# A change to a kernel

A Trainium2 kernel in raw Bass. Each change is traced through the code before it is run; then its result is given, and at the end why.

## The inputs

The reference program's inputs, by name, type and shape:

~~~text
x: float32 [32, 128, 32, 32]
L0_conv_gamma: float32 [128]
L0_conv_beta: float32 [128]
L0_conv_w_in: float32 [256, 128]
L0_conv_b_in: float32 [256]
L0_conv_w_ih: float32 [512, 256]
L0_conv_b_ih: float32 [512]
L0_conv_w_hh: float32 [512, 512]
L0_conv_b_hh: float32 [512]
L0_conv_w_out: float32 [128, 512]
L0_conv_b_out: float32 [128]
L0_ffn_router_w: float32 [128, 8]
L0_ffn_router_b: float32 [8]
L0_ffn_expert_w: float32 [8, 128, 128]
L0_ffn_expert_b: float32 [8, 128]
L1_conv_kernel: float32 [128, 9, 1, 128]
L1_conv_bias: float32 [128]
L1_ffn_W: float32 [128, 128]
L1_ffn_V: float32 [128, 128]
L1_ffn_gamma: float32 [128]
L1_ffn_beta: float32 [128]
~~~

## The kernel

This version passes the check below. Parts that the changes do not touch are left out, as marked.

~~~python
import concourse.bass as bass
from concourse import mybir
from contextlib import ExitStack
F32R = mybir.dt.float32r
F32 = mybir.dt.float32
BF16 = mybir.dt.bfloat16
U32 = mybir.dt.uint32
ALU = mybir.AluOpType
ACT = mybir.ActivationFunctionType
B, C, HH, WW = 32, 128, 32, 32
L = HH * WW
STEPS = 4
TOK = STEPS * B
GROUPS = L // STEPS
PER_ROW = WW // STEPS
IMGS = B // PER_ROW
RIN, RH = 256, 512
KI, KH = RIN // 128, RH // 128
NE = 8
TAPS, PAD = 9, 4
EPS_C, EPS_T, EPS_BN = 1e-6, 1e-5, 1e-5
LAG = dict(z=0, rnn=1, moe=2, put=3, conv=PER_ROW + 3, ln=PER_ROW + 4, wx=PER_ROW + 5)
def stages_in(slot):
    return frozenset(s for s, lag in LAG.items() if 0 <= slot - lag < GROUPS)
def segments():
    pairs = (GROUPS + max(LAG.values()) + 1) // 2
    kind = [(stages_in(2 * p), stages_in(2 * p + 1), stages_in(2 * p + 2)) for p in range(pairs)]
    out = []
    for p in range(pairs):
        if out and kind[p] == kind[out[-1][0]]:
            out[-1][1] += 1
        else:
            out.append([p, 1])
    return [tuple(x) for x in out]
def metaformer(nc, x, w_inT, b_in, w_ihT, b_ih, w_hhT, b_hh, w_outT, b_out, gamma0, beta0,
               router_w, router_b, expert_w, expert_b, conv_w, conv_b, ffn_w, ffn_vT, gamma1, beta1,
               lt_rows, out):
    ctx = ExitStack()
    with ctx:
        def sb(name, shape, dt=F32):
            return ctx.enter_context(nc.sbuf_tensor(name, shape, dt))
        def sem(name):
            return ctx.enter_context(nc.semaphore(name))
        X = sb("X", [128, B, L])
        XR = sb("XR", [128, 2, L])
        LROW = sb("LROW", [128, 2, WW, B])
        CI = sb("CI", [128, 2, B, WW])
        Y = sb("Y", [128, B, WW])
        WHH = sb("WHH", [128, KH, RH])
        WIH = sb("WIH", [128, KI, RH])
        WIN = sb("WIN", [128, RIN])
        WINS = sb("WINS", [128, RIN])
        WOUT = sb("WOUT", [128, KH, C])
        EWH, EWL = (sb(n, [128, NE * C], F32R) for n in ("EWH", "EWL"))
        RW = sb("RW", [128, NE])
        CW = sb("CW", [128, TAPS * C])
        FW = sb("FW", [128, C])
        FWT = sb("FWT", [128, C])
        VT = sb("VT", [128, C])
        EB = sb("EB", [NE, C])
        RB = sb("RB", [128, NE])
        BIN = sb("BIN", [128, KI])
        ZB = sb("ZB", [128, KI])
        BOUT = sb("BOUT", [128, 1])
        CB = sb("CB", [128, 1])
        G0, B0, G1, B1 = (sb(n, [128, 1]) for n in ("G0", "B0", "G1", "B1"))
        BX = sb("BX", [3 * KH, 128], BF16)
        SEL = sb("SEL", [3 * KH, KH * B], BF16)
        IDRW = sb("IDRW", [128, 128 + NE])
        IDN, RWC = IDRW[:, 0:128], IDRW[:, 128:128 + NE]
        STX = sb("STX", [128, 2, 4, 6])
        MVX = sb("MVX", [128, 4, 4, 2])
        VX, MX0, RX, NX = (sb(n, [128, 4, 4]) for n in ("VX", "MX0", "RX", "NX"))
        IOTA = sb("IOTA", [128, NE])
        NHALF = sb("NHALF", [128, 4])
        WXS = sb("WXS", [128, GROUPS // 2, 6])
# ... lines 77 to 81 left out
        XIN = sb("XIN", [128, 2, TOK])
        TH = sb("TH", [128, KI, TOK])
        INP = sb("INP", [128, 2, KI, TOK])
        HTOK = sb("HTOK", [128, 128])
        H = sb("H", [128, 2, KH, STEPS, B])
        TC = sb("TC", [128, TOK])
        TCH, TCL = (sb(n, [128, TOK], F32R) for n in ("TCH", "TCL"))
        ACC = sb("ACC", [128, C])
        ACC2 = sb("ACC2", [128, C])
        XLT = sb("XLT", [128, C])
        LTOK = sb("LTOK", [128, C])
        T3C = sb("T3C", [128, TOK])
        LC = sb("LC", [128, TOK])
        CC = sb("CC", [128, IMGS, WW + 2 * PAD])
        GP = sb("GP", [128, 128])
        GR = sb("GR", [128, NE])
        GA = sb("GA", [128, NE])
        GB = sb("GB", [128, NE])
        GT = sb("GT", [NE, TOK])
        LG = sb("LG", [128, NE])
        MX = sb("MX", [128, 8])
        IX = sb("IX", [128, 8], U32)
        IXF = sb("IXF", [128, 8])
        EX, DN, G_1, G_2 = (sb(n, [128, 1]) for n in ("EX", "DN", "G_1", "G_2"))
        ST1, ST2, ST3 = (sb(n, [128, 6]) for n in ("ST1", "ST2", "ST3"))
        MV1, MV2, MV3 = (sb(n, [128, 2]) for n in ("MV1", "MV2", "MV3"))
        V1, V2, V3, V0, V4 = (sb(n, [128, 1]) for n in ("V1", "V2", "V3", "V0", "V4"))
        R1, R2, R3 = (sb(n, [128, 1]) for n in ("R1", "R2", "R3"))
        bank = [ctx.enter_context(nc.psum_tensor(f"bank{i}", [128, 512], F32)) for i in range(8)]
        bPRE = bank[0:2]
        EPS_BANKS = [bank[2], bank[3]]
        bZ, bC, bT, bM = bank[4], bank[5], bank[6], bank[7]
        WXSF = WXS[:, :, :].rearrange("p t s -> p (t s)")
        BRA = WXSF[0:1, 0:RH]
        BRB = INP[0:1, :, :, :].rearrange("p a k n -> p (a k n)")
        BHI = WXSF[0:1, 512:768].bitcast(BF16)
        BMID = XIN[0:1, :, :].rearrange("p a n -> p (a n)").bitcast(BF16)
        CEN = HTOK
        BLO = TH[0:1, :, :].rearrange("p k n -> p (k n)").bitcast(BF16)
        STAT0 = H[:, 0, :, :, :].rearrange("p k s b -> p (k s b)")[:, 0:64 * 6].rearrange("p (t s) -> p t s", s=6)
        FWS, FWST = T3C, LC
        XS = CI[:, :, :, :].rearrange("p a b w -> p (a b w)").rearrange("p (u n) -> p u n", u=4)
        XT = LROW[:, :, :, :].rearrange("p a w b -> p (a w b)").rearrange("p (u n) -> p u n", u=4)
        EWRAW = Y[:, :, :].rearrange("p b w -> p (b w)")
        XF = X[:, :, :].rearrange("p b l -> p (b l)")
        YS = Y[:, :, :].rearrange("p b w -> p (b w)").rearrange("p (w b) -> p w b", w=WW)
        x_ld = [sem(f"x_ld{i}") for i in range(4)]
        w_ld = sem("w_ld")
        b3_ld = sem("b3_ld")
        consts = sem("consts")
        pool_own, dve_own = sem("pool_own"), sem("dve_own")
        (tin_ps, mvx_ready, rx_ready, xt_ready, tout_ps, x_ready, norm_done, ewc_ps, ewc_sb, mv0_ready, r0_ready, zb_ps, sh0_ready,
         zb_ready, ys_zero, fwt_ps, fwt_sb) = (sem(n) for n in (
             "tin_ps", "mvx_ready", "rx_ready", "xt_ready", "tout_ps", "x_ready", "norm_done", "ewc_ps", "ewc_sb", "mv0_ready", "r0_ready",
             "zb_ps", "sh0_ready", "zb_ready", "ys_zero", "fwt_ps", "fwt_sb"))
        b_split, b_rows = sem("b_split"), sem("b_rows")
        (xin_ready, z_ps, th_ready, inp_ready, pre_ready, tanh_done, ht_ps, h_sb, o_ps, tc_ready, t1_ps, moe_ps,
         mv1_ready, r1_ready, mx_ready, e_ready, g_ready, gt_ps, gt_sb, acc_ps, acc_sb, comb_done, mv2_ready,
         r2_ready, xlt_ready, t23_ps, xl_sb, cc_ready, conv_ps, y_ready, t3c_ready, t4_ps, mv3_ready, r3_ready,
         l_tok, t5_ps, lc_sb, wx_ps, wxs, lrow, spilled, xr_ld) = (sem(n) for n in (
             "xin_ready", "z_ps", "th_ready", "inp_ready", "pre_ready", "tanh_done", "ht_ps", "h_sb", "o_ps", "tc_ready", "t1_ps",
             "moe_ps", "mv1_ready", "r1_ready", "mx_ready", "e_ready", "g_ready", "gt_ps", "gt_sb",
             "acc_ps", "acc_sb", "comb_done", "mv2_ready", "r2_ready", "xlt_ready", "t23_ps", "xl_sb", "cc_ready",
             "conv_ps", "y_ready", "t3c_ready", "t4_ps", "mv3_ready", "r3_ready", "l_tok", "t5_ps", "lc_sb",
             "wx_ps", "wxs", "lrow", "spilled", "xr_ld"))
        (mv4_ready, r4_ready, fws_ready, fwst_ps, fwst_sb, lr_ld, wx2_ps, pre2, y2, added, stored) = (
            sem(n) for n in ("mv4_ready", "r4_ready", "fws_ready", "fwst_ps", "fwst_sb", "lr_ld", "wx2_ps", "pre2",
                             "y2", "added", "stored"))
        stx, mv_own = sem("stx"), sem("mv_own")
        tch_ready, tcl_ready = sem("tch_ready"), sem("tcl_ready")
        (pv1, pv2, pv3, x3_ready, comb, st1, st2, st3, lg, gate, gr_ready, px1, px2) = (sem(n) for n in (
            "pv1", "pv2", "pv3", "x3_ready", "comb", "st1", "st2", "st3", "lg", "gate", "gr_ready", "px1", "px2"))
        SEGS = segments()
        WARM = (512, 512, 384)
        ZERO = INP[:, 0, :, :].rearrange("p k n -> p (k n)").bitcast(BF16)
        weights = [(WHH[:, :, :], w_hhT), (WIH[:, :, :], w_ihT), (WIN[:, :], w_inT), (WOUT[:, :, :], w_outT),
                   (EWRAW, expert_w), (RW[:, :], router_w), (CW[:, :], conv_w), (FW[:, :], ffn_w), (VT[:, :], ffn_vT),
                   (EB[:, :], expert_b), (BIN[:, :], b_in), (BOUT[:, :], b_out), (CB[:, :], conv_b),
                   (G0[:, :], gamma0), (B0[:, :], beta0), (G1[:, :], gamma1), (B1[:, :], beta1),
                   (BRA, b_ih), (BRB, b_hh), (RB[:, :], router_b.partition_broadcast(128))]
        W_LD = 16 * len(weights)
        sp_waits, pool_waits, dve_waits = sem("sp_waits"), sem("pool_waits"), sem("dve_waits")
        def wait_first(eng, s, value, count):
            eng.wait_ge(s, value)
            eng.sem_inc(count, 1)
        block = ctx.enter_context(nc.Block())
        def run(body):
            def over(eng):
                for p0, n in SEGS:
                    def pair(p, base):
                        for s in (0, 1):
                            body(p * 2 + s, s, stages_in(base + s), stages_in(base + s + 1))
                    if n == 1:
                        pair(p0, 2 * p0)
                    else:
                        with eng.Fori(p0, p0 + n) as p:
                            pair(p, 2 * p0)
            return over
        CHUNKS = B * L // 512
        def skewed(eng, first, second, lag):
            for t in range(8):
                first(t, t % 4)
                if t >= lag:
                    second(t - lag, (t - lag) % 4)
            with eng.Fori(2, CHUNKS // 4) as k:
                for u in range(4):
                    first(k * 4 + u, u)
                    second(k * 4 + (u - lag), (u - lag) % 4)
            for t in range(CHUNKS - lag, CHUNKS):
                second(t, t % 4)
        @block.sync
        def _(sp):
            def x_chunk(k, u, first=False):
                if not first:
                    wait_first(sp, tin_ps, (k - 1) * 4 + u + 1, sp_waits)
                sp.dma_start(XS[:, u, :], x[bass.ds((k & 15) * 2 + u // 2, 1), :, 512 * (u % 2):512 * (u % 2) + 512
                                            ].rearrange("b c l -> (b c) l")).then_inc(x_ld[u], 16)
            for u in range(4):
                x_chunk(0, u, first=True)
            with sp.Fori(1, 16) as k:
                for u in range(4):
                    x_chunk(k, u)
            def some_row(r):
                return r & (HH - 1)
            def xr_load(r):
                wait_first(sp, xr_ld, 16 * r, sp_waits)
                sp.dma_start(xr_row(r), x_row(r)).then_inc(xr_ld, 16)
            def xr_row(r):
                return XR[:, bass.ds(r & 1, 1), :].rearrange("p a (b w) -> p (a b) w", b=B)
            def x_row(r):
                return x[:, :, bass.ds(some_row(r) * WW, WW)].rearrange("b c w -> c b w")
            def spill(r):
                wait_first(sp, lrow, PER_ROW * (r + 1), sp_waits)
                wait_first(sp, spilled, 16 * (r + 2), sp_waits)
                sp.dma_start(lt_rows[bass.ds(some_row(r), 1), :, :].rearrange("r c n -> (r c) n"),
                             LROW[:, bass.ds(r & 1, 1), :, :].rearrange("p a w b -> p (a w b)")).then_inc(spilled, 16)
            for r in range(4):
                if r >= 2:
                    wait_first(sp, tc_ready, PER_ROW * (r - 1), sp_waits)
                xr_load(r)
            with sp.Fori(0, HH - 4) as r:
                spill(r)
                wait_first(sp, tc_ready, PER_ROW * (r + 3), sp_waits)
                xr_load(r + 4)
            def lr_load(r):
                wait_first(sp, lr_ld, 16 * r, sp_waits)
                sp.dma_start(XR[:, bass.ds(r & 1, 1), :].rearrange("p a n -> p (a n)"),
                             lt_rows[bass.ds(some_row(r), 1), :, :].rearrange("r c n -> (r c) n")).then_inc(lr_ld, 16)
            for r in range(HH - 4, HH):
                spill(r)
                if r == HH - 4:
                    wait_first(sp, tc_ready, GROUPS, sp_waits)
                    lr_load(0)
                    lr_load(1)
            wait_first(sp, spilled, 16 * (HH + 2), sp_waits)
            def four_rows(q, loads):
                for u in range(loads):
                    wait_first(sp, wx2_ps, 16 * q + 4 * u + 4, sp_waits)
                    lr_load(q * 4 + u + 2)
                wait_first(sp, added, 8 * q + 8, sp_waits)
                sp.dma_start(out[:, :, bass.ds((q & 7) * 4 * WW, 4 * WW)].rearrange("b c l -> c b l"),
                             X[:, :, bass.ds((q & 7) * 4 * WW, 4 * WW)]).then_inc(stored, 16)
            with sp.Fori(0, HH // 4 - 1) as q:
                four_rows(q, 4)
            four_rows(HH // 4 - 1, 2)
            wait_first(sp, stored, 16 * (HH // 4), sp_waits)
        @block.gpsimd
        def _(pool):
            own = [0]
            def link(ins):
                own[0] += 1
                ins.then_inc(pool_own, 1)
                pool.wait_ge(pool_own, own[0])
# ... lines 255 to 257 left out
            pool.wait_ge(consts, 1)
            nc.gpsimd.tensor_scalar(CEN[:, :], IDN, -1.0 / C, None, ALU.add).then_inc(consts, 1)
            for e in range(NE):
                nc.gpsimd.memset(IOTA[:, e:e + 1], float(e)).then_inc(consts, 1)
# ... lines 262 to 267 left out
            nc.gpsimd.memset(GP[:, :], 0.0).then_inc(consts, 1)
            nc.gpsimd.memset(H[:, 1, :, :, :], 0.0).then_inc(consts, 1)
            link(nc.gpsimd.memset(NHALF[:, :], -0.5))
            def rstd(r, v, mv, eps, ready):
                link(nc.gpsimd.tensor_scalar(v[:, :], mv[:, 1:2], eps, None, ALU.add))
                nc.gpsimd.tensor_tensor(r[:, :], v[:, :], NHALF[:, 0:1], ALU.pow).then_inc(ready, 1)
            with pool.Fori(0, CHUNKS // 4) as k:
                for u in range(4):
                    t = k * 4 + u
                    pool.wait_ge(mvx_ready, t + 1)
                    nc.gpsimd.tensor_tensor(RX[:, u, :], VX[:, u, :], NHALF[:, :], ALU.pow).then_inc(px1, 1)
                    pool.wait_ge(px1, t + 1)
                    nc.gpsimd.tensor_tensor(NX[:, u, :], MX0[:, u, :], RX[:, u, :], ALU.mult).then_inc(rx_ready, 1)
            pool.wait_ge(ewc_sb, 3)
            nc.gpsimd.memset(Y[:, :, :], 0.0).then_inc(ys_zero, 1)
            nc.gpsimd.memset(V3[:, :], 0.0).then_inc(spilled, 16)
            nc.gpsimd.memset(V2[:, :], 0.0).then_inc(spilled, 16)
            pool.wait_ge(mv0_ready, 1)
            rstd(R0, V0, MV0, EPS_BN, r0_ready)
            def gather(i, s):
                nc.gpsimd.tensor_copy(XIN[:, s, :].rearrange("p (s b) -> p s b", s=STEPS),
                                      X[:, :, bass.ds((i & (GROUPS - 1)) * STEPS, STEPS)].rearrange("p b s -> p s b")
                                      ).then_inc(xin_ready, 1)
            pool.wait_ge(norm_done, 64)
            pool.wait_ge(b_rows, 16 * 3 * KH)
            gather(0, 0)
            pool.wait_ge(ys_zero, 1)
            def slot(i, s, on, nxt):
                q, l, n, o = i - LAG["conv"], i - LAG["ln"], i - LAG["put"], i - LAG["moe"]
                if "conv" in on:
                    if "put" in on:
                        pool.wait_ge(xl_sb, n)
                    else:
                        pool.wait_ge(xl_sb, GROUPS)
                    pool.wait_ge(conv_ps, q)
                    pool.wait_ge(y_ready, q)
                    b0 = (q & (PER_ROW - 1)) * IMGS
                    row = (q >> 3) & (HH - 1)
                    nc.gpsimd.tensor_tensor(
                        CC[:, :, PAD:PAD + WW],
                        CI[:, :, :, :].rearrange("p a b w -> p (a b) w")[:, bass.ds((row & 1) * B + b0, IMGS), :],
                        Y[:, bass.ds(b0, IMGS), :], ALU.add).then_inc(cc_ready, 1)
                if "z" in nxt:
                    wait_first(pool, z_ps, i, pool_waits)
                    gather(i + 1, 1 - s)
                if "moe" in on:
                    wait_first(pool, tc_ready, o + 1, pool_waits)
                    nc.gpsimd.tensor_copy(TCH[:, :], TC[:, :]).then_inc(tch_ready, 1)
                    pool.wait_ge(tch_ready, o + 1)
                    nc.gpsimd.tensor_tensor(TCL[:, :], TC[:, :], TCH[:, :], ALU.subtract).then_inc(tcl_ready, 1)
                if "ln" in on:
                    wait_first(pool, mv3_ready, l + 1, pool_waits)
                    nc.gpsimd.tensor_scalar(V3[:, :], MV3[:, 1:2], EPS_T, None, ALU.add).then_inc(pv3, 1)
                    pool.wait_ge(pv3, l + 1)
                    nc.gpsimd.tensor_tensor(R3[:, :], V3[:, :], NHALF[:, 0:1], ALU.pow).then_inc(r3_ready, 1)
                if "put" in on:
                    wait_first(pool, mv2_ready, n + 1, pool_waits)
                    nc.gpsimd.tensor_scalar(V2[:, :], MV2[:, 1:2], EPS_C, None, ALU.add).then_inc(pv2, 1)
                    pool.wait_ge(pv2, n + 1)
                    nc.gpsimd.tensor_tensor(R2[:, :], V2[:, :], NHALF[:, 0:1], ALU.pow).then_inc(r2_ready, 1)
                if "moe" in on:
                    wait_first(pool, mv1_ready, o + 1, pool_waits)
                    nc.gpsimd.tensor_scalar(V1[:, :], MV1[:, 1:2], EPS_T, None, ALU.add).then_inc(pv1, 1)
                    pool.wait_ge(pv1, o + 1)
                    nc.gpsimd.tensor_tensor(R1[:, :], V1[:, :], NHALF[:, 0:1], ALU.pow).then_inc(r1_ready, 1)
                if "conv" in on:
                    pool.wait_ge(y_ready, q + 1)
                    pool.wait_ge(t4_ps, q)
                    b0 = (q & (PER_ROW - 1)) * IMGS
                    row = (q >> 3) & (HH - 1)
                    here = X[:, bass.ds(b0, IMGS), bass.ds(row * WW, WW)]
                    t3 = T3C[:, :].rearrange("p (b w) -> p b w", b=IMGS)
                    nc.gpsimd.tensor_tensor(t3, here, Y[:, bass.ds(b0, IMGS), :], ALU.add).then_inc(t3c_ready, 1)
                    wait_first(pool, t3c_ready, q + 1, pool_waits)
                    nc.gpsimd.tensor_copy(here, t3).then_inc(x3_ready, 1)
                if "ln" in on:
                    pool.wait_ge(lc_sb, l + 1)
                    row = (l >> 3) & (HH - 1)
                    wait_first(pool, spilled, 16 * row + 16, pool_waits)
                    nc.gpsimd.tensor_copy(
                        LROW[:, :, :, :].rearrange("p a w b -> p (a w) b")[
                            :, bass.ds((row & 1) * WW, WW), bass.ds((l & (PER_ROW - 1)) * IMGS, IMGS)],
                        LC[:, :].rearrange("p (b w) -> p w b", b=IMGS)).then_inc(lrow, 1)
            run(slot)(pool)
            pool.wait_ge(x3_ready, GROUPS)
            nc.gpsimd.memset(INP[:, 0, :, :], 0.0)
            nc.gpsimd.memset(YS[:, WW - 1, :], 0.0).then_inc(y2, 1)
            pool.wait_ge(mv4_ready, 1)
            rstd(R4, V4, MV4, EPS_BN, r4_ready)
        @block.scalar
        def _(act):
            for dst, src in weights:
                act.dma_start(dst, src).then_inc(w_ld, 16)
            def normed(t, u):
                act.wait_ge(rx_ready, t + 1)
                for j in range(4):
                    last = nc.scalar.activation(XT[:, u, j * 128:(j + 1) * 128], bank[u][:, j * 128:(j + 1) * 128],
                                                ACT.Identity, scale=RX[:, u, j:j + 1], bias=NX[:, u, j:j + 1])
                last.then_inc(xt_ready, 1)
            def evict(t, u):
                act.wait_ge(tout_ps, t + 1)
                nc.scalar.copy(XF[:, bass.ds((t & (CHUNKS - 1)) * 512, 512)], bank[4 + u][:, :]).then_inc(x_ready, 1)
            skewed(act, normed, evict, 2)
            act.wait_ge(b_split, 1)
            for j in range(KH):
                for part, src in enumerate((BHI, BMID, BLO)):
                    act.dma_start(BX[3 * j + part:3 * j + part + 1, :], src[:, j * 128:(j + 1) * 128]).then_inc(b_rows, 16)
            def slot(i, s, on, nxt):
                g, o, n, q, l = i - 1, i - LAG["moe"], i - LAG["put"], i - LAG["conv"], i - LAG["ln"]
                def step(t):
                    if "rnn" in on:
                        act.wait_ge(pre_ready, STEPS * g + t + 1)
                        nc.scalar.activation(HTOK[:, :], bPRE[t % 2][:, 0:128], ACT.Tanh).then_inc(tanh_done, 1)
                    if t == 0 and "put" in on:
                        act.wait_ge(gt_ps, n + 1)
                        nc.scalar.copy(GT[:, :], bM[0:NE, 256:256 + TOK]).then_inc(gt_sb, 1)
                    if "rnn" in on:
                        act.wait_ge(ht_ps, STEPS * g + t + 1)
                        nc.scalar.copy(H[:, 1 - s, :, t, :], bPRE[t % 2][:, 128:256].rearrange("p (k b) -> p k b", k=KH)
                                       ).then_inc(h_sb, 1)
                step(0)
                if "put" in on:
                    act.wait_ge(acc_ps, n + 1)
                    act.wait_ge(t23_ps, n)
                    nc.scalar.copy(ACC[:, :], bT[:, 0:C]).then_inc(acc_sb, 1)
                if "z" in on:
                    act.wait_ge(z_ps, i + 1)
                    act.wait_ge(inp_ready, i)
                    for k in range(KI):
                        last = nc.scalar.activation(TH[:, k, :], bZ[:, k * TOK:(k + 1) * TOK], ACT.Tanh,
                                                    bias=ZB[:, k:k + 1])
                    last.then_inc(th_ready, 1)
                step(1)
                step(2)
                if "conv" in on:
                    act.wait_ge(conv_ps, q + 1)
                    nc.scalar.activation(Y[:, bass.ds((q & (PER_ROW - 1)) * IMGS, IMGS), :],
                                         bC[:, 0:TOK].rearrange("p (b w) -> p b w", b=IMGS), ACT.Relu,
                                         bias=CB[:, 0:1]).then_inc(y_ready, 1)
                if "moe" in on:
                    act.wait_ge(mx_ready, o + 1)
                    nc.scalar.activation(EX[:, :], MX[:, 0:1], ACT.Exp, scale=-1.0, bias=MX[:, 1:2]).then_inc(e_ready, 1)
                step(3)
                if "put" in on:
                    act.wait_ge(t23_ps, n + 1)
                    nc.scalar.copy(X[:, :, bass.ds((n & (GROUPS - 1)) * STEPS, STEPS)].rearrange("p b s -> p s b"),
                                   bC[:, 0:TOK].rearrange("p (s b) -> p s b", s=STEPS))
                    nc.scalar.copy(
                        CI[:, :, :, :].rearrange("p a b w -> p (a b) w")[
                            :, bass.ds(((n >> 3) & 1) * B, B), bass.ds((n & (PER_ROW - 1)) * STEPS, STEPS)
                        ].rearrange("p b s -> p s b"),
                        bC[:, TOK:2 * TOK].rearrange("p (s b) -> p s b", s=STEPS)).then_inc(xl_sb, 1)
                if "ln" in on:
                    act.wait_ge(t5_ps, l + 1)
                    if "wx" in on:
                        act.wait_ge(wx_ps, l)
                        act.wait_ge(lrow, l)
                    nc.scalar.copy(LC[:, :], bC[:, 2 * C:3 * C]).then_inc(lc_sb, 1)
            run(slot)(act)
            act.wait_ge(fwst_sb, 1)
            def row(r, first=False):
                for w in range(WW):
                    if w % 16 == 15 and not (first and w == 15):
                        act.wait_ge(added, 2 * r + w // 16)
                    act.wait_ge(pre2, WW * r + w + 1)
                    nc.scalar.activation(YS[:, w, :], bank[w // 16][:, (w % 16) * B:(w % 16 + 1) * B], ACT.Sigmoid,
                                         bias=SH1[:, 0:1]).then_inc(y2, 1)
            row(0, first=True)
            with act.Fori(1, HH) as r:
                row(r)
        @block.vector
        def _(dve):
            own = [0]
            def link(ins):
                own[0] += 1
                ins.then_inc(dve_own, 1)
                dve.wait_ge(dve_own, own[0])
# ... lines 445 to 451 left out
            def over_channels(t, u):
# ... lines 453 to 463 left out
                nc.vector.tensor_scalar(MX0[:, u, :], MVX[:, u, :, 0], -1.0, None, ALU.mult)
                nc.vector.tensor_scalar(VX[:, u, :], MVX[:, u, :, 1], EPS_C, None, ALU.add).then_inc(mvx_ready, 1)
            def over_tokens(t, u):
                at = t & (CHUNKS - 1)
                dve.wait_ge(x_ready, t + 1)
                nc.vector.bn_stats(STAT0[:, bass.ds(at, 1), :].rearrange("p t s -> p (t s)"),
                                   XF[:, bass.ds(at * 512, 512)]).then_inc(norm_done, 1)
            for t in range(4):
                over_channels(t, t)
# ... lines 473 to 497 left out
            def slot(i, s, on, nxt):
                o, n, l, w = i - LAG["moe"], i - LAG["put"], i - LAG["ln"], i - LAG["wx"]
                if "moe" in on:
                    dve.wait_ge(o_ps, o + 1)
                    dve.wait_ge(xr_ld, 16 * ((o >> 3) + 1))
                    dve.wait_ge(moe_ps, o)
                    src = XR[:, :, :].rearrange("p a (b w) -> p (a b) w", b=B)[
                        :, bass.ds(((o >> 3) & 1) * B, B), bass.ds((o & (PER_ROW - 1)) * STEPS, STEPS)]
                    nc.vector.scalar_tensor_tensor(
                        TC[:, :].rearrange("p (s b) -> p s b", s=STEPS), bM[:, 0:TOK].rearrange("p (s b) -> p s b", s=STEPS),
                        BOUT[:, 0:1], src.rearrange("p b s -> p s b"), ALU.add, ALU.add).then_inc(tc_ready, 1)
                if "z" in on:
                    dve.wait_ge(th_ready, i + 1)
# ... lines 511 to 515 left out
                def experts(es):
                    for e in es:
                        src = EPS_BANKS[e // 4][:, (e % 4) * C:(e % 4 + 1) * C]
                        acc = (ACC, ACC2)[e % 2]
                        if e >= 2:
                            dve.wait_ge(comb, NE * n + e - 1)
                        if e == 1:
                            ins = nc.vector.tensor_scalar(ACC2[:, :], src, GR[:, 1:2], None, ALU.mult)
                        else:
                            ins = nc.vector.scalar_tensor_tensor(acc[:, :], src, GR[:, e:e + 1], acc[:, :], ALU.mult, ALU.add)
                        ins.then_inc(comb, 1)
# ... lines 527 to 538 left out
                if "put" in on:
                    experts(range(4, NE))
                    dve.wait_ge(comb, NE * n + NE)
                    nc.vector.tensor_tensor(ACC[:, :], ACC[:, :], ACC2[:, :], ALU.add).then_inc(comb_done, 1)
                if "ln" in on:
                    dve.wait_ge(r3_ready, l + 1)
                    nc.vector.tensor_scalar(LTOK[:, :], bT[:, 256:256 + C], MV3[:, 0:1], R3[:, 0:1],
                                            ALU.subtract, ALU.mult).then_inc(l_tok, 1)
                if "put" in on:
                    dve.wait_ge(comb_done, n + 1)
                    nc.vector.bn_stats(ST2[:, :], ACC[:, :]).then_inc(st2, 1)
                    wait_first(dve, st2, n + 1, dve_waits)
                    nc.vector.bn_aggr(MV2[:, :], ST2[:, :]).then_inc(mv2_ready, 1)
# ... lines 552 to 560 left out
                if "moe" in on:
# ... lines 562 to 570 left out
                    nc.vector.tensor_copy(IXF[:, :], IX[:, :])
                    nc.vector.tensor_scalar(DN[:, :], EX[:, :], 1.0, None, ALU.add).then_inc(gate, 1)
                    dve.wait_ge(gate, 5 * o + 2)
                    nc.vector.reciprocal(G_1[:, :], DN[:, :]).then_inc(gate, 1)
# ... lines 575 to 583 left out
                    dve.wait_ge(g_ready, o + 1)
                    nc.vector.tensor_scalar(GR[:, :], GP[:, 0:NE], R1[:, 0:1], None, ALU.mult).then_inc(gr_ready, 1)
                    dve.wait_ge(gr_ready, o + 1)
                if "wx" in on and s != LAG["wx"] % 2:
                    dve.wait_ge(wx_ps, w + 1)
                    nc.vector.bn_stats(WXS[:, bass.ds((w >> 1) & (GROUPS // 2 - 1), 1), :].rearrange("p t s -> p (t s)"),
                                       bZ[:, 256:256 + 2 * TOK]).then_inc(wxs, 1)
            run(slot)(dve)
            dve.wait_ge(wxs, GROUPS // 2)
            nc.vector.bn_aggr(MV4[:, :], WXS[:, :, :].rearrange("p t s -> p (t s)")).then_inc(mv4_ready, 1)
            dve.wait_ge(r4_ready, 1)
            link(nc.vector.tensor_tensor(SC1[:, :], G1[:, :], R4[:, :], ALU.mult))
            nc.vector.tensor_scalar(FWS[:, :], FW[:, :], SC1[:, 0:1], None, ALU.mult).then_inc(fws_ready, 1)
            link(nc.vector.tensor_tensor(TMP1[:, :], MV4[:, 0:1], SC1[:, :], ALU.mult))
            link(nc.vector.tensor_tensor(SH1[:, :], B1[:, :], TMP1[:, :], ALU.subtract))
            dve.wait_ge(fwst_ps, 1)
            nc.vector.tensor_copy(FWST[:, :], bank[7][:, 0:C]).then_inc(fwst_sb, 1)
            with dve.Fori(0, HH) as r:
                for h in range(2):
                    dve.wait_ge(y2, WW * r + 16 * (h + 1) + 1)
                    here = X[:, :, bass.ds((r & (HH - 1)) * WW + 16 * h, 16)]
                    nc.vector.tensor_tensor(here, here, YS[:, 16 * h:16 * h + 16, :].rearrange("p w b -> p b w"),
                                            ALU.add).then_inc(added, 1)
        @block.tensor
        def _(pe):
            mm = nc.tensor.matmul
            pe.wait_ge(consts, 1)
            def tokens(t, u):
                pe.wait_ge(x_ld[u], 16 * (t // 4 + 1) if isinstance(t, int) else 4 * (t - u) + 16)
                if not isinstance(t, int) or t >= 4:
                    pe.wait_ge(xt_ready, t - 3)
                for j in range(4):
                    last = nc.tensor.transpose(bank[u][:, j * 128:(j + 1) * 128], XS[:, u, j * 128:(j + 1) * 128],
                                               IDN)
                last.then_inc(tin_ps, 1)
            def channels(t, u):
                pe.wait_ge(xt_ready, t + 1)
                if not isinstance(t, int) or t >= 4:
                    pe.wait_ge(x_ready, t - 3)
                for j in range(4):
                    last = nc.tensor.transpose(bank[4 + u][:, j * 128:(j + 1) * 128], XT[:, u, j * 128:(j + 1) * 128],
                                               IDN)
                last.then_inc(tout_ps, 1)
            skewed(pe, tokens, channels, 3)
            pe.wait_ge(norm_done, 64)
            pe.wait_ge(w_ld, W_LD)
            pe.wait_ge(consts, 2)
            for h in range(2):
                mm(bank[h][:, :], CEN[:, :], EWRAW[:, 512 * h:512 * h + 512], start=True, stop=True).then_inc(ewc_ps, 1)
            mm(bank[2][:, 0:NE], CEN[:, :], RW[:, :], start=True, stop=True).then_inc(ewc_ps, 1)
            nc.tensor.transpose(bank[3][:, 0:C], FW[:, :], IDN).then_inc(ewc_ps, 1)
            pe.wait_ge(ewc_sb, 4)
# ... lines 636 to 642 left out
            def slot(i, s, on, nxt):
                g, o, n = i - 1, i - LAG["moe"], i - LAG["put"]
                q, l, w = i - LAG["conv"], i - LAG["ln"], i - LAG["wx"]
                def inputs(t, par):
                    pre = bPRE[t % 2]
                    mm(pre[:, 0:128], SEL[:, :], BX[:, :], start=True, stop=False, skip_group_check=True)
                    for k in range(KI):
                        for j in range(KH):
                            mm(pre[B * j:B * j + B, 0:128], INP[:, par, k, t * B:(t + 1) * B],
                               WIH[:, k, j * 128:(j + 1) * 128], start=False, stop=False, skip_group_check=True)
                def step(t):
# ... lines 654 to 668 left out
                    if t == 0 and "put" in on:
                        pe.wait_ge(g_ready, n + 1)
                        nc.tensor.transpose(bM[:, 256:256 + TOK], GP[:, :], IDN).then_inc(gt_ps, 1)
                    if "rnn" in on:
                        pe.wait_ge(tanh_done, STEPS * g + t + 1)
                        nc.tensor.transpose(bPRE[t % 2][:, 128:256], HTOK[:, :], IDN).then_inc(ht_ps, 1)
                step(0)
                if "z" in on:
                    pe.wait_ge(xin_ready, i + 1)
                    if "wx" in on:
                        pe.wait_ge(wxs, w >> 1)
                    for k in range(KI):
                        last = mm(bZ[:, k * TOK:(k + 1) * TOK], WINS[:, k * 128:(k + 1) * 128], XIN[:, s, :],
                                  start=True, stop=True)
                    last.then_inc(z_ps, 1)
                if "put" in on:
                    pe.wait_ge(gt_sb, n + 1)
                    mm(bT[:, 0:C], GT[:, :], EB[:, :], start=False, stop=True, skip_group_check=True).then_inc(acc_ps, 1)
                if "moe" in on:
                    pe.wait_ge(h_sb, STEPS * (o + 1))
# ... lines 689 to 693 left out
                if "ln" in on:
                    if "put" in on:
                        pe.wait_ge(acc_sb, n + 1)
                    pe.wait_ge(t3c_ready, l + 1)
                    nc.tensor.transpose(bT[:, 256:256 + C], T3C[:, :], IDN).then_inc(t4_ps, 1)
                if "conv" in on:
                    pe.wait_ge(cc_ready, q + 1)
                    if "ln" in on:
                        pe.wait_ge(lc_sb, l)
                def expert_part(p):
                    h, k = p // 3, p % 3
                    tok, w4 = ((TCH, EWH), (TCH, EWL), (TCL, EWH))[k]
                    return mm(EPS_BANKS[h][:, :], tok[:, :], w4[:, 512 * h:512 * h + 512], start=(k == 0), stop=(k == 2))
                def taps(a, b):
                    for k in range(a, b):
                        last = mm(bC[:, 0:TOK].rearrange("p (b w) -> p b w", b=IMGS), CW[:, k * C:(k + 1) * C],
                                  CC[:, :, k:k + WW], start=(k == 0), stop=(k == TAPS - 1))
                    return last
# ... lines 712 to 716 left out
                if "moe" in on:
                    pe.wait_ge(tc_ready, o + 1)
                    if "ln" in on:
                        pe.wait_ge(l_tok, l + 1)
                    mm(bT[:, 0:C + NE], TC[:, :], IDRW[:, :], start=True, stop=True, skip_group_check=True
                       ).then_inc(t1_ps, 1)
# ... lines 723 to 730 left out
                if "wx" in on:
                    if "z" in on:
                        pe.wait_ge(inp_ready, i + 1)
                    else:
                        pe.wait_ge(wxs, w >> 1)
                    pe.wait_ge(lc_sb, w + 1)
                    half = TOK * ((s + LAG["wx"]) % 2)
                    mm(bZ[:, 256 + half:256 + half + TOK], FWT[:, :], LC[:, :], start=True, stop=True).then_inc(wx_ps, 1)
                if "ln" in on:
                    if "conv" in on:
                        pe.wait_ge(y_ready, q + 1)
                    pe.wait_ge(l_tok, l + 1)
                    nc.tensor.transpose(bC[:, 2 * C:3 * C], LTOK[:, :], IDN).then_inc(t5_ps, 1)
                if "put" in on:
                    pe.wait_ge(xlt_ready, n + 1)
                    if "conv" in on:
                        pe.wait_ge(y_ready, q + 1)
                    nc.tensor.transpose(bC[:, 0:C], ACC[:, :], IDN)
                    nc.tensor.transpose(bC[:, C:2 * C], XLT[:, :], IDN).then_inc(t23_ps, 1)
            run(slot)(pe)
            pe.wait_ge(fws_ready, 1)
            nc.tensor.transpose(bank[7][:, 0:C], FWS[:, :], IDN).then_inc(fwst_ps, 1)
            pe.wait_ge(fwst_sb, 1)
            def inputs(r, quarter):
                pe.wait_ge(lr_ld, 16 * (r + 1))
                at = 8 * B * (quarter % 2)
                src = XR[:, :, :].rearrange("p a (w b) -> p (a w) b", b=B)
                mm(bank[quarter // 2][:, at:at + 8 * B].rearrange("p (w b) -> p w b", b=B), FWST[:, :],
                   src[:, bass.ds((r & 1) * WW + 8 * quarter, 8), :],
                   start=(quarter % 2 == 0), stop=True, skip_group_check=True).then_inc(wx2_ps, 1)
            inputs(0, 0)
            inputs(0, 1)
            def zeros(cols):
                mm(bank[6][:, 0:cols], ZERO[:, 0:128], ZERO[:, 0:cols], start=True, stop=True)
            def row(r, last_row):
                for w in range(WW):
                    pe.wait_ge(y2, WW * r + w + 1)
                    mm(bank[w // 16][:, (w % 16) * B:(w % 16 + 1) * B], VT[:, :], YS[:, (w - 1) % WW, :],
                       start=False, stop=True, skip_group_check=True).then_inc(pre2, 1)
                    if w in (4, 8):
                        inputs(r, 2 + w // 8)
                    elif w in (20, 24) and not last_row:
                        inputs(r + 1, w // 8 - 2)
                    else:
                        for cols in WARM:
                            zeros(cols)
            with pe.Fori(0, HH - 1) as r:
                row(r, False)
            row(HH - 1, True)
def kernel(x, L0_conv_gamma, L0_conv_beta, L0_conv_w_in, L0_conv_b_in, L0_conv_w_ih, L0_conv_b_ih, L0_conv_w_hh,
           L0_conv_b_hh, L0_conv_w_out, L0_conv_b_out, L0_ffn_router_w, L0_ffn_router_b, L0_ffn_expert_w,
           L0_ffn_expert_b, L1_conv_kernel, L1_conv_bias, L1_ffn_W, L1_ffn_V, L1_ffn_gamma, L1_ffn_beta):
    import numpy as np
    import concourse.bacc as bacc
    from concourse.bass_utils import run_bass_kernel_spmd
    def parts(w):
        w = np.asarray(w)
        return w.reshape(-1, 128, w.shape[-1]).transpose(1, 0, 2)
    def col(v):
        return np.asarray(v).reshape(-1, 128).T
    def row(v):
        return np.asarray(v).reshape(1, -1)
    ins = dict(
# ... lines 794 to 806 left out
    for name, a in ins.items():
        a = np.ascontiguousarray(a)
        arrays[f"in_{name}"] = a
        args[name] = nc.dram_tensor(f"in_{name}", a.shape, mybir.dt.from_np(a.dtype), kind="ExternalInput").ap()
    lt_rows = nc.dram_tensor("lt_rows", (HH, C, L), F32).ap()
    out = nc.dram_tensor("out", (B, C, L), F32, kind="ExternalOutput").ap()
# ... lines 813 to 816 left out
~~~

## The check

Each version is built for the chip and then run in the instruction-level simulator with its race detector on. The run must end, and the outputs must be finite and agree with the reference within bounds. A version can fail by a data race, a semaphore race, a deadlock, NaN or inf, wrong values, a read of memory that it has not written, or a refusal by the build. The simulator fills memory that was never written with NaN and refuses most reads of bytes that still belong to an earlier tile.

## Change 1, to the kernel above

~~~diff
--- before.py
+++ after.py
@@ -43,7 +43,6 @@
             return ctx.enter_context(nc.semaphore(name))
         X = sb("X", [128, B, L])
         XR = sb("XR", [128, 2, L])
-        LROW = sb("LROW", [128, 2, WW, B])
         CI = sb("CI", [128, 2, B, WW])
         Y = sb("Y", [128, B, WW])
         WHH = sb("WHH", [128, KH, RH])
@@ -121,7 +120,7 @@
         STAT0 = H[:, 0, :, :, :].rearrange("p k s b -> p (k s b)")[:, 0:64 * 6].rearrange("p (t s) -> p t s", s=6)
         FWS, FWST = T3C, LC
         XS = CI[:, :, :, :].rearrange("p a b w -> p (a b w)").rearrange("p (u n) -> p u n", u=4)
-        XT = LROW[:, :, :, :].rearrange("p a w b -> p (a w b)").rearrange("p (u n) -> p u n", u=4)
+        XT = XR[:, :, :].rearrange("p a n -> p (a n)").rearrange("p (u n) -> p u n", u=4)
         EWRAW = Y[:, :, :].rearrange("p b w -> p (b w)")
         XF = X[:, :, :].rearrange("p b l -> p (b l)")
         YS = Y[:, :, :].rearrange("p b w -> p (b w)").rearrange("p (w b) -> p w b", w=WW)
@@ -138,12 +137,12 @@
         (xin_ready, z_ps, th_ready, inp_ready, pre_ready, tanh_done, ht_ps, h_sb, o_ps, tc_ready, t1_ps, moe_ps,
          mv1_ready, r1_ready, mx_ready, e_ready, g_ready, gt_ps, gt_sb, acc_ps, acc_sb, comb_done, mv2_ready,
          r2_ready, xlt_ready, t23_ps, xl_sb, cc_ready, conv_ps, y_ready, t3c_ready, t4_ps, mv3_ready, r3_ready,
-         l_tok, t5_ps, lc_sb, wx_ps, wxs, lrow, spilled, xr_ld) = (sem(n) for n in (
+         l_tok, t5_ps, lc_sb, wx_ps, wxs, spilled, xr_ld) = (sem(n) for n in (
              "xin_ready", "z_ps", "th_ready", "inp_ready", "pre_ready", "tanh_done", "ht_ps", "h_sb", "o_ps", "tc_ready", "t1_ps",
              "moe_ps", "mv1_ready", "r1_ready", "mx_ready", "e_ready", "g_ready", "gt_ps", "gt_sb",
              "acc_ps", "acc_sb", "comb_done", "mv2_ready", "r2_ready", "xlt_ready", "t23_ps", "xl_sb", "cc_ready",
              "conv_ps", "y_ready", "t3c_ready", "t4_ps", "mv3_ready", "r3_ready", "l_tok", "t5_ps", "lc_sb",
-             "wx_ps", "wxs", "lrow", "spilled", "xr_ld"))
+             "wx_ps", "wxs", "spilled", "xr_ld"))
         (mv4_ready, r4_ready, fws_ready, fwst_ps, fwst_sb, lr_ld, wx2_ps, pre2, y2, added, stored) = (
             sem(n) for n in ("mv4_ready", "r4_ready", "fws_ready", "fwst_ps", "fwst_sb", "lr_ld", "wx2_ps", "pre2",
                              "y2", "added", "stored"))
@@ -210,30 +209,35 @@
                 return XR[:, bass.ds(r & 1, 1), :].rearrange("p a (b w) -> p (a b) w", b=B)
             def x_row(r):
                 return x[:, :, bass.ds(some_row(r) * WW, WW)].rearrange("b c w -> c b w")
-            def spill(r):
-                wait_first(sp, lrow, PER_ROW * (r + 1), sp_waits)
-                wait_first(sp, spilled, 16 * (r + 2), sp_waits)
-                sp.dma_start(lt_rows[bass.ds(some_row(r), 1), :, :].rearrange("r c n -> (r c) n"),
-                             LROW[:, bass.ds(r & 1, 1), :, :].rearrange("p a w b -> p (a w b)")).then_inc(spilled, 16)
-            for r in range(4):
-                if r >= 2:
-                    wait_first(sp, tc_ready, PER_ROW * (r - 1), sp_waits)
-                xr_load(r)
-            with sp.Fori(0, HH - 4) as r:
-                spill(r)
-                wait_first(sp, tc_ready, PER_ROW * (r + 3), sp_waits)
-                xr_load(r + 4)
+            def row(r, between=None):
+                for u in range(PER_ROW):
+                    wait_first(sp, lc_sb, PER_ROW * r + u + 1, sp_waits)
+                    sp.dma_start(lt_rows[bass.ds(some_row(r), 1), :, u * TOK:(u + 1) * TOK].rearrange("r c n -> (r c) n"),
+                                 LC[:, :]).then_inc(spilled, 16)
+                    if u == 6 and between:
+                        between()
             def lr_load(r):
                 wait_first(sp, lr_ld, 16 * r, sp_waits)
                 sp.dma_start(XR[:, bass.ds(r & 1, 1), :].rearrange("p a n -> p (a n)"),
                              lt_rows[bass.ds(some_row(r), 1), :, :].rearrange("r c n -> (r c) n")).then_inc(lr_ld, 16)
-            for r in range(HH - 4, HH):
-                spill(r)
-                if r == HH - 4:
-                    wait_first(sp, tc_ready, GROUPS, sp_waits)
-                    lr_load(0)
-                    lr_load(1)
-            wait_first(sp, spilled, 16 * (HH + 2), sp_waits)
+            def next_x(r):
+                wait_first(sp, tc_ready, PER_ROW * (r + 2), sp_waits)
+                xr_load(r + 3)
+            def first_lt():
+                wait_first(sp, tc_ready, GROUPS, sp_waits)
+                lr_load(0)
+                lr_load(1)
+            wait_first(sp, tout_ps, CHUNKS, sp_waits)
+            for r in range(3):
+                if r == 2:
+                    wait_first(sp, tc_ready, PER_ROW, sp_waits)
+                xr_load(r)
+            with sp.Fori(0, HH - 3) as r:
+                row(r, lambda: next_x(r))
+            row(HH - 3)
+            row(HH - 2, first_lt)
+            row(HH - 1)
+            wait_first(sp, spilled, 16 * GROUPS, sp_waits)
             def four_rows(q, loads):
                 for u in range(loads):
                     wait_first(sp, wx2_ps, 16 * q + 4 * u + 4, sp_waits)
@@ -280,8 +284,6 @@
                     nc.gpsimd.tensor_tensor(NX[:, u, :], MX0[:, u, :], RX[:, u, :], ALU.mult).then_inc(rx_ready, 1)
             pool.wait_ge(ewc_sb, 3)
             nc.gpsimd.memset(Y[:, :, :], 0.0).then_inc(ys_zero, 1)
-            nc.gpsimd.memset(V3[:, :], 0.0).then_inc(spilled, 16)
-            nc.gpsimd.memset(V2[:, :], 0.0).then_inc(spilled, 16)
             pool.wait_ge(mv0_ready, 1)
             rstd(R0, V0, MV0, EPS_BN, r0_ready)
             def gather(i, s):
@@ -340,14 +342,6 @@
                     nc.gpsimd.tensor_tensor(t3, here, Y[:, bass.ds(b0, IMGS), :], ALU.add).then_inc(t3c_ready, 1)
                     wait_first(pool, t3c_ready, q + 1, pool_waits)
                     nc.gpsimd.tensor_copy(here, t3).then_inc(x3_ready, 1)
-                if "ln" in on:
-                    pool.wait_ge(lc_sb, l + 1)
-                    row = (l >> 3) & (HH - 1)
-                    wait_first(pool, spilled, 16 * row + 16, pool_waits)
-                    nc.gpsimd.tensor_copy(
-                        LROW[:, :, :, :].rearrange("p a w b -> p (a w) b")[
-                            :, bass.ds((row & 1) * WW, WW), bass.ds((l & (PER_ROW - 1)) * IMGS, IMGS)],
-                        LC[:, :].rearrange("p (b w) -> p w b", b=IMGS)).then_inc(lrow, 1)
             run(slot)(pool)
             pool.wait_ge(x3_ready, GROUPS)
             nc.gpsimd.memset(INP[:, 0, :, :], 0.0)
@@ -421,7 +415,7 @@
                     act.wait_ge(t5_ps, l + 1)
                     if "wx" in on:
                         act.wait_ge(wx_ps, l)
-                        act.wait_ge(lrow, l)
+                        act.wait_ge(spilled, 16 * l)
                     nc.scalar.copy(LC[:, :], bC[:, 2 * C:3 * C]).then_inc(lc_sb, 1)
             run(slot)(act)
             act.wait_ge(fwst_sb, 1)
@@ -754,10 +748,10 @@
             def inputs(r, quarter):
                 pe.wait_ge(lr_ld, 16 * (r + 1))
                 at = 8 * B * (quarter % 2)
-                src = XR[:, :, :].rearrange("p a (w b) -> p (a w) b", b=B)
+                src = XR[:, bass.ds(r & 1, 1), :].rearrange("p a (b w) -> p (a b) w", b=B)[
+                    :, :, 8 * quarter:8 * quarter + 8].rearrange("p b w -> p w b")
                 mm(bank[quarter // 2][:, at:at + 8 * B].rearrange("p (w b) -> p w b", b=B), FWST[:, :],
-                   src[:, bass.ds((r & 1) * WW + 8 * quarter, 8), :],
-                   start=(quarter % 2 == 0), stop=True, skip_group_check=True).then_inc(wx2_ps, 1)
+                   src, start=(quarter % 2 == 0), stop=True, skip_group_check=True).then_inc(wx2_ps, 1)
             inputs(0, 0)
             inputs(0, 1)
             def zeros(cols):
~~~

### Trace

1. The diff, hunk by hunk.
 - `LROW` is removed (8 KiB per partition).
 - `XT` becomes a view of `XR` instead of `LROW`.
 - Semaphore `lrow` is removed from both name lists.
 - SP: `spill` is replaced by `row`, which sends `LC` in eight pieces per row to `lt_rows`, each adding 16 to `spilled`. The x loads run three rows ahead, after a new wait on `tout_ps`; the final wait is `16 * GROUPS`.
 - Pool: the two memsets that seeded `spilled` and the `LC` to `LROW` copy are removed, with their waits on `lc_sb` and `spilled`.
 - Act: `wait_ge(lrow, l)` becomes `wait_ge(spilled, 16 * l)`.
 - PE: `src` in the second-pass `inputs` is a strided (b w) view of `XR`.

2. `XT` over `XR`. Sizes agree: 4*512 = 2048 and 2*1024 = 2048 fp32. Could an x row land on `XT` while PE still transposes from it? `wait_first(sp, tout_ps, CHUNKS, sp_waits)` waits for 64, the increment of the last transpose of chunk 63. The Trainium skill's TensorE page says MATMULs start and complete in program order, so all `XT` reads are over, and act's writes of `XT` precede those reads through `xt_ready`. The line closes it.

3. x loads. Rows 0 and 1 go at once, row 2 after `tc_ready` 8. In the loop, `next_x(r)` waits for `tc_ready` 8(r+2) and loads row r+3 into half (r+1)&1, whose row r+1 has then been consumed. For r = 0: `tc_ready` 16, row 3. For r = 14: `tc_ready` 128, row 17. For r = 28, the last trip of `Fori(0, HH - 3)`: `tc_ready` 240, row 31. All 32 rows are loaded, and `xr_load` keeps one DMA in flight through `xr_ld`.

4. Can SP hang? Row r, u = 6 waits for `lc_sb` 8r+7, produced in slot 8r+18, where the moe stage has reached o = 8r+16, so `tc_ready` 8r+16 is already due earlier. Row r+3 is first needed at o = 8r+24, slot 8r+26, and the load is issued around slot 8r+18. The u = 6 DMA is issued before `between()`, so act's next `LC` write, which needs `spilled` 16*(8r+7), is not held by it. In row 30, `first_lt` needs `tc_ready` 256, produced in slot 257, while `lc_sb` 247 comes in slot 258. No cycle appears.

5. `LC` inside the loop. Act's waits before it writes piece l stand under `if "wx" in on`. With ln lag 12 and wx lag 13, slot 12 (l = 0) has no wx and needs no wait. For l = 1 it waits for `wx_ps` 1 and `spilled` 16; for l = 128, 128 and 2048; for l = 255 (slot 267, wx still on), 255 and 4080. Does more than one DMA share `spilled` at once? DMA l needs `lc_sb` l+1, which needs `spilled` 16*l, so only one is in flight, and each full count means its DMA has landed, as the skill's DMA page requires. The reuse is safe within the loop.

6. DRAM ordering. `lr_load(0)` and `lr_load(1)` run after `lc_sb` 247, which act raised after `spilled` 16*246 = 3936; rows 0 and 1 are the first 16 DMAs, total 256. Later rows are loaded in `four_rows`, after `spilled` 4096. `XR` is free for `lr_load(0)` and `lr_load(1)`, because `tc_ready` 256 has been met. These orders hold.

7. Layout. `LC` holds (b w) for 4 images, `TOK` = 128 = 4*32, so piece u fills columns 128u to 128u+127, and the row is (b w) over 32 images. The new `src` takes half r&1, views it as 32 b by 32 w, slices 8 w and swaps to w b: [128, 8, 32], matching the output's (w b). The steps lie along the free dimension. The values agree.

8. Waits that left Pool. Is `R3` overwritten before DVE reads it, now that `lc_sb` no longer holds Pool? Pool's next `V3`/`R3` waits for `mv3_ready` l+2. PE waits for `l_tok` l+1 before the transpose into `bC`, and only in the next slot writes the new `bT` columns. The `MV3` producer is in left-out lines; its statistics of that `bT` data would follow. No fault is printed here. `T3C` has its own `t4_ps` wait. `V2` and `V3` are written before each use, so dropping the memsets loses no data.

9. Who else uses `LC` after the loop? `FWS, FWST = T3C, LC`: DVE writes it in `nc.vector.tensor_copy(FWST[:, :], bank[7][:, 0:C])`. The question is whether that write follows the last spill, DMA 255, which reads `LC[:, :]` after `lc_sb` 256.
 - Printed DVE waits on the way: `wxs` 128, `r4_ready` 1, `fwst_ps` 1.
 - `wxs` rests on `wx_ps` 256, meaning PE has read `LC`, and so on `lc_sb` 256. That lets the DMA start; it says nothing of its end.
 - `r4_ready` comes from Pool after `x3_ready` and `mv4_ready`. Pool's removed copy used to read `LC` itself, before its later `r4_ready`, which tied that read to DVE. That link is gone, and the new reader is a DMA.
 - `fwst_ps` comes from PE, which waits only for `fws_ready`.
 - The printed `spilled` waits are act's, at most 4080, covering DMA 254, and SP's 4096.

10. Could SP's 4096 reach DVE through another semaphore? After it, SP enters `four_rows`, whose first wait is `wx2_ps` 4. The matmuls raising it use `FWST`, so they come after the write in question. `lr_ld` 1 and 2 were issued in row 30, before DMA 255. No chain exists. The left-out DVE lines in `slot` are untouched by the diff, and the old `spilled` counts never reached 4096, so no useful wait fits there.

11. Thus DMA 255's read of `LC` (512 bytes per partition) and DVE's `FWST` write to the same bytes are unordered. Both start after `lc_sb` 256: one has about 2 µs of DMA latency, the other a chain of small operations over DVE, Pool and PE. If the write lands first, row 31's last four images are spilled as weights.

12. Weighing: aliasing, row counts, layout and progress close on the quoted lines. The `LC`/`FWST` pair is unordered on every schedule, whatever the timing usually gives. The forecast is that the race detector reports a data race on `LC`, between the last spill DMA and the DVE copy into `FWST`.

Verdict before the run: it fails with a data race (chance of passing: 12 in 100).

### Result

The version failed with a data race.

~~~text
RaceCondition: Single-core race (core 0)
WRITE(LC) without proper synchronization with prior op READ(LC) that updates spilled to 4096, but this WRITE only waited on spilled >= 4080. The prior op is SDMA packets on HWDGE queue of SP (qSPDynamicHW) engines 0,1,2,3,4,5,6,7,8,9,10,11,12,13,14,15 (#353 on engine 0).
Prior Instruction I-311 :  SP DMACopy out=[dt.float32@lt_rows_set+4064128:[[1024, 128], [1, 128]]] in=[dt.float32@LC_set:[[128, 128], [1, 128]]] queue=qSPDynamicHW mode=Copy oob_is_err=True cce_op=AluOpType.bypass single_packet=False ant_dge_precooked=True  update:S[spilled]+=16
Current Instruction I-3839 : DVE TensorCopy wait:S[fwst_ps]>=1 out=[dt.float32@LC_set:[[128, 128], [1, 128]]] in=[dt.float32@bank7_set:[[512, 128], [1, 128]]]  update:S[fwst_sb]++1
~~~

## Trying a fix

Steps 9 to 11 found this: I-311 is DMA 255, raising `spilled` to 4096; I-3839 is the `FWST` copy, whose knowledge of `spilled` ends at act's 4080. DVE must wait for the full `16 * GROUPS` before writing there.

~~~diff
--- before.py
+++ after.py
@@ -591,4 +591,5 @@
             link(nc.vector.tensor_tensor(TMP1[:, :], MV4[:, 0:1], SC1[:, :], ALU.mult))
             link(nc.vector.tensor_tensor(SH1[:, :], B1[:, :], TMP1[:, :], ALU.subtract))
+            dve.wait_ge(spilled, 16 * GROUPS)
             dve.wait_ge(fwst_ps, 1)
             nc.vector.tensor_copy(FWST[:, :], bank[7][:, 0:C]).then_inc(fwst_sb, 1)
~~~

A count of 4096 means all 256 spill DMAs have landed, so the last read of `LC` precedes the copy. No later increment of `spilled` exists. The new wait cannot hang: DMA 255 needs only `lc_sb` 256, and nothing before it needs `fwst_sb`. The remaining risk is a fault in the second pass that the race hid, such as the strided `src` on PE; its layout and the `XR` reuse counts agree, so passing is likely. Chance of passing: 90 in 100.

The patched version passed the check.

The run confirms that DVE's wait for `16 * GROUPS` clears the reported race and ends without a hang; the patched version was not run on a chip. It cures the fault. It gives up the overlap of DVE's `FWST` copy, and of what follows it, with the last spill. The same wait on PE, beside `pe.wait_ge(fws_ready, 1)`, would order the copy through `fwst_ps`.

## Why change 1 failed

The deciding rule is the DMA page of the Trainium skill: only the full completion count shows that a DMA is done. `lc_sb` 256 only lets the last spill start.

In the passing kernel the spill read `LROW`. `LC` was read by Pool's copy, which comes before Pool's `r4_ready` increment, and DVE waits for that.

A chip has no such order either, so a late DMA could put weights into row 31's last four images.

The trace in hindsight. The forecast was right, by the real cause. Steps 9 and 10 decided it, and they hold: the alias, act's largest wait, and no chain from SP's wait for 4096 to DVE.

Recounted: loads up to row 31 at `tc_ready` 240; `lc_sb` 247 in slot 258; 16*246 = 3936; 16*255 = 4080; old `spilled` at most 16*34 = 544.

Step 8 rested partly on the left-out `MV3` producer, step 10 partly on left-out DVE lines. The message settles the latter for this pair; the patched version raises no complaint about the former or about the row loads, layout and waits of steps 2 to 7. Step 11's corruption is not run.

To carry over. When a buffer becomes the source of a DMA, look up every alias of that buffer and check that each later compute instruction that writes those bytes, after the loop too, is ordered after the completion of every DMA that reads them before it, for example by its own wait or through another engine's.
